# A change to a kernel

A Trainium2 kernel in raw Bass. Each change is traced through the code before it is run; then its result is given, and at the end why.

## The inputs

The reference program's inputs, by name, type and shape:

~~~text
x: float32 [6250, 256]
src: int32 [206250]
dst: int32 [206250]
L0_gnn_W: float32 [256, 64]
L0_gnn_Wl: float32 [4, 64]
L0_gnn_Wr: float32 [4, 64]
L0_gnn_b: float32 [64]
L0_mix_t: float32 [4]
L0_mix_w_qkv: float32 [256, 384]
L0_mix_mem_kv: float32 [2, 4, 32, 4]
L0_mix_w_out: float32 [128, 256]
L0_mix_b_out: float32 [256]
L0_mix_g_out: float32 [256]
L0_mix_g_pre: float32 [256]
L0_ffn_router_w: float32 [8, 256]
L0_ffn_w1: float32 [8, 256, 256]
L0_ffn_b1: float32 [8, 256]
L0_ffn_w2: float32 [8, 256, 256]
L0_ffn_b2: float32 [8, 256]
~~~

## The kernel

This version passes the check below. Parts that the changes do not touch are left out, as marked.

~~~python
import concourse.bass as bass
from concourse import mybir
from contextlib import ExitStack
ALU = mybir.AluOpType
ACT = mybir.ActivationFunctionType
AX = mybir.AxisListType
F32 = mybir.dt.float32
I32 = mybir.dt.int32
U32 = mybir.dt.uint32
P = 128
LN_EPS = 1e-5
TINY = 1e-12
ROW_BITS = 7
# ... lines 14 to 16 left out
def make_plan(levels):
    plan = []
# ... lines 19 to 26 left out
def inner(x, w, part):
    v = x[:, part[0]:part[1], :].rearrange("p t (g b l) -> p (t g) b l", b=2, l=w)
    return v[:, :, 0, :], v[:, :, 1, :]
# ... lines 30 to 32 left out
def outer(x, u, nb):
    n = nb // (2 * u) * (2 * u)
    pairs = []
# ... lines 36 to 43 left out
def enter_pairs(k, part, nb):
    top = ROW_BITS * 2
    if k < top:
        return [(lambda x, d=d: directed(x, 1 << (k - ROW_BITS - 1), 1, d, part), 2 * d - 1) for d in range(2)], None
    if k == top:
        last = nb - 1
        end = min(part[1], last)
        res = []
        for d in range(2):
            first = part[0] + (part[0] + d) % 2
            res.append((lambda x, s=first: tuple(x[:, s:end:2, c * 64:c * 64 + 64] for c in range(2)), 2 * d - 1))
        if part[1] == nb:
            res.append((lambda x: tuple(x[:, last:nb, c * 64:c * 64 + 64] for c in range(2)), 1))
        return res, None
    if k == top + 1:
        def pick(x, d):
            v = x[:, 0:12, :].rearrange("p (q d b) m -> p q d b m", d=2, b=2)
            return v[:, :, d, 0, :], v[:, :, d, 1, :]
        return [(lambda x, d=d: pick(x, d), 2 * d - 1) for d in range(2)], (12, 13, 1)
    if k == top + 2:
        return [(lambda x, q=q: (x[:, 4 * q:4 * q + 2, :], x[:, 4 * q + 2:4 * q + 4, :]), 1 if q == 1 else -1)
                for q in range(3)], (12, 13, 1)
    if k == top + 3:
        return [(lambda x: (x[:, 0:4, :], x[:, 4:8, :]), -1), (lambda x: (x[:, 8:9, :], x[:, 12:13, :]), 1)], (9, 12, -1)
    return [(lambda x: (x[:, 0:5, :], x[:, 8:13, :]), 1)], (5, 8, -1)
def run(eng, n, unroll, head, body):
    end = head + (n - head) // unroll * unroll
    for i in range(head):
        body(i, i % unroll)
    if end > head:
        with eng.Fori(0, (end - head) // unroll) as turn:
            for u in range(unroll):
                body(turn * unroll + (head + u), (head + u) % unroll)
    for i in range(end, n):
        body(i, i % unroll)
def after(eng, sem, i, lag, per=1):
    if isinstance(i, int) and i < lag:
        return
    eng.wait_ge(sem, (i - lag + 1) * per)
def bcast(ap, axis, n):
    v = ap.unsqueeze(axis)
    shape = list(v.shape)
    shape[axis] = n
    return v.broadcast_to(shape)
def gps_layer(nc, x, src, dst, W, Wl, Wr, gnn_b, w_qkv, mem_kv, w_out, b_out, g_out, g_pre,
              router_w, w1, b1, w2, b2, out):
    N, D = x.shape
    E = src.shape[0]
    HD, C = Wl.shape
    _, MH, MD, MEM = mem_kv.shape
    HID = MH * MD
    NE, _, F = w1.shape
    T = -(-N // P)
    TAIL = N - (T - 1) * P
    SCALE = float(MD) ** -0.5
    KC = D // P
    TS = 7
    NS = T // TS
    HALFT = TS * P // 2
    assert T == TS * NS and HID == P and D == HD * C and F == D
    BLK = P * P
    NB = -(-E // BLK)
    LEVELS = (NB * BLK - 1).bit_length()
# ... lines 107 to 110 left out
    HALVES = ((0, 8), (8, NB))
    GT = 2
    GE = GT * P
    RING = 8
    HOTS = 8
    NG = (E + T * (GE - 1)) // GE
    GW = C + HD
    RW = D + HD
    GC = -(-NG // P)
    assert RING % HOTS == 0 and NB * BLK - E >= GE
    plan = make_plan(LEVELS)
    enters = [(n, s) for n, s in enumerate(plan) if s[0] == "enter"]
# ... lines 123 to 126 left out
    with ExitStack() as ctx:
        def sb(name, shape, dt=F32):
            return ctx.enter_context(nc.sbuf_tensor(name, shape, dt))
        def sem(name):
            return ctx.enter_context(nc.semaphore(name))
        ps = ctx.enter_context(nc.psum_tensor("ps", [P, 8, 512], F32))
        ident = sb("ident", [P, P])
        ones = sb("ones", [P, P])
# ... lines 135 to 140 left out
        base = sb("base", [P, T, D])
# ... lines 142 to 144 left out
        rsc = sb("rsc", [P, T])
        tmpT = sb("tmpT", [P, T])
        el_all = sb("el_all", [P, T, HD + 1])
        big = sb("big", [P, T * RW])
        kv = big[:, 0:T * 2 * HID].rearrange("p (t c) -> p t c", t=T)
        att = big[:, 0:T * D].rearrange("p (t c) -> p t c", t=T)
        acc = big[:, :].rearrange("p (t c) -> p t c", t=T)
        n_sort = NB * P
        A_Q, A_TB = 0, T * HID
        A_E = A_TB + T * GW
        A_K = A_E + 2 * n_sort
# ... lines 156 to 162 left out
        arena = sb("arena", [P, max(A_END1, A_END2)])
        q_all = arena[:, A_Q:A_TB].rearrange("p (t c) -> p t c", t=T)
        tb = arena[:, A_TB:A_E].rearrange("p (t c) -> p t c", t=T)
        src_i = arena[:, A_E:A_E + n_sort].bitcast(I32).rearrange("p (t l) -> p t l", t=NB)
        dst_i = arena[:, A_E + n_sort:A_K].bitcast(I32).rearrange("p (t l) -> p t l", t=NB)
        pair = arena[:, A_E:A_K].rearrange("p (t l c) -> p t l c", t=NB, c=2)
        keys = [arena[:, A_K + i * n_sort:A_K + (i + 1) * n_sort].rearrange("p (t l) -> p t l", t=NB) for i in range(2)]
        right = arena[:, A_K + 2 * n_sort:A_END1].rearrange("p (t l) -> p t l", t=NB)
        w1_s = arena[:, A_W1:A_W2].rearrange("p (e k f) -> p e k f", e=NE, k=KC)
        w2_s = arena[:, A_W2:A_Y].rearrange("p (e k f) -> p e k f", e=NE, k=KC)
        yT = [arena[:, A_Y + i * KC * TS * P:A_Y + (i + 1) * KC * TS * P].rearrange("p (k n) -> p k n", k=KC) for i in range(2)]
        hT = [arena[:, A_H + i * KC * TS * P:A_H + (i + 1) * KC * TS * P].rearrange("p (k n) -> p k n", k=KC) for i in range(2)]
        low = arena[:, A_X:A_X + TS * D].rearrange("p (t c) -> p t c", t=TS)
        mid = arena[:, A_X + TS * D:A_END2].rearrange("p (t c) -> p t c", t=TS)
        spare = arena[:, A_END1:A_END2]
        stats = spare[:, 0:T * 6].rearrange("p (t s) -> p t s", t=T)
# ... lines 179 to 184 stand in the diff
        CQ = GW + HD
        wlr = sb("wlr", [2 * HD, C])
        wlrT = sb("wlrT", [C, 2 * HD])
        gpre_t = sb("gpre_t", [P, KC])
        wout_s = sb("wout_s", [P, D])
        rows_b = sb("rows_b", [P, 2, D])
        gnnb_t = sb("gnnb_t", [P, C])
        mk_t = sb("mk_t", [P, 2, MEM])
        rw_s = sb("rw_s", [NE, D])
        rwT = sb("rwT", [P, KC, NE])
        b1_t = sb("b1_t", [P, NE, KC])
        b2_s = sb("b2_s", [NE, D])
        xn = [sb(f"xn{i}", [P, D]) for i in range(2)]
        xnT = [sb(f"xnT{i}", [P, KC, P]) for i in range(2)]
        kmx = sb("kmx", [P, 4])
        kmaxp = sb("kmaxp", [P, P])
        kdiag, kmaxb = xn[1][:, 0:P], xn[1][:, P:2 * P]
        mexp = sb("mexp", [P, MEM])
        memT = sb("memT", [MEM, 2, P])
        ctxm = sb("ctxm", [P, P])
        mixw = sb("mixw", [P, D])
        qst = sb("qst", [P, 2, T * MH])
        qT = xnT[0][:, 0, :], xnT[1][:, 0, :]
        sq = xn[0]
        ss = sb("ss", [P, T])
        cnt = sb("cnt", [P, T])
# ... lines 211 to 216 left out
        nthr = sb("nthr", [P, T])
# ... lines 218 to 238 left out
        combT = arena[0:NE, A_X:A_X + TS * P].rearrange("p (t n) -> p t n", t=TS)
        turned = ps[:, 0:4, :].rearrange("p a (b m) -> p (a b) m", m=P)[:, 0:NB, :]
        s_const = sem("s_const")
        s_pad = sem("s_pad")
        s_w = sem("s_w")
        s_xl = sem("s_xl")
        s_edges = sem("s_edges")
        s_step = sem("s_step")
        s_once = sem("s_once")
        s_aonce = sem("s_aonce")
        s_xn = sem("s_xn")
# ... lines 250 to 256 stand in the diff
        s_ksub = sem("s_ksub")
        s_kexp = sem("s_kexp")
        s_qTp = sem("s_qTp")
        s_qT = sem("s_qT")
        s_mixp = sem("s_mixp")
        s_arow = sem("s_arow")
        s_afin = sem("s_afin")
        s_key = sem("s_key")
        s_cnt = sem("s_cnt")
        s_turned = sem("s_turned")
        s_right = sem("s_right")
# ... lines 268 to 270 left out
        s_zero = sem("s_zero")
        s_kd = [sem(f"s_kd{i}") for i in range(RING)]
        s_gat = [sem(f"s_gat{i}") for i in range(RING)]
# ... lines 274 to 297 left out
        at = {}
        def sl(i, n=1):
            return slice(i, i + n) if isinstance(i, int) else bass.ds(i, n)
# ... lines 301 to 318 left out
        def _(dve):
            n = [0]
            def step(ins, name=None):
                ins.then_inc(s_step, 1)
                n[0] += 1
                if name:
                    at[name] = n[0]
                dve.wait_ge(s_step, n[0])
# ... lines 327 to 334 left out
            dve.wait_ge(s_once, 1)
# ... lines 336 to 344 left out
            for k in range(KC):
                step(dve.tensor_scalar(wcat[:, k, CQ:], wcat[:, k, CQ:], gpre_t[:, k:k + 1], None, ALU.mult))
            dve.wait_ge(s_once, 2)
            step(dve.tensor_copy(wcat[:, :, C:CQ], ps[:, 5, 0:KC * 2 * HD].rearrange("p (k h) -> p k h", k=KC)), "wcat")
            dve.wait_ge(s_xl, 16 * 5)
            for t in range(T):
                ins = dve.bn_stats(stats[:, t, :], base[:, t, :])
            step(ins)
            for t in range(T):
                ins = dve.bn_aggr(mv[:, t, :], stats[:, t, :])
            step(ins, "mv")
            dve.wait_ge(s_aonce, 1)
            step(dve.reciprocal(rstd[:, :], tmpT[:, :]))
            step(dve.scalar_tensor_tensor(out=nmr[:, :], in0=mv[:, :, 0], scalar=-1.0, in1=rstd[:, :], op0=ALU.mult, op1=ALU.mult), "nmr")
            step(dve.tensor_tensor(tmpT[:, :], mv[:, :, 1], rstd[:, :], ALU.mult))
            step(dve.tensor_tensor(tmpT[:, :], tmpT[:, :], rstd[:, :], ALU.mult), "norm2")
            dve.wait_ge(s_aonce, 2)
# ... lines 362 to 438 stand in the diff
            m, cur, done, entries = 1, 0, [1, 1], 0
            for kind, side, k, j in plan:
                a, b = keys[cur], keys[1 - cur]
                if (k, j) == (ROW_BITS, ROW_BITS - 1):
                    dve.wait_ge(s_key, m)
                    dve.tensor_scalar(b, a, sign7[:, 0:1], None, ALU.mult).then_inc(s_key, 1)
                    m += 1
                    done, cur = [m, m], 1 - cur
                    a, b = b, a
                if kind == "plain" and j >= 2 * ROW_BITS:
                    dve.wait_ge(s_key, m)
                    reads, lone = outer(a, 1 << (j - 2 * ROW_BITS), NB)
                    for (al, ah), (bl, bh) in zip(reads, outer(b, 1 << (j - 2 * ROW_BITS), NB)[0]):
                        dve.tensor_tensor(bl, al, ah, ALU.min).then_inc(s_key, 1)
                        dve.tensor_tensor(bh, al, ah, ALU.max).then_inc(s_key, 1)
                        m += 2
                    dve.tensor_copy(b[:, lone[0]:lone[1], :], a[:, lone[0]:lone[1], :]).then_inc(s_key, 1)
                    m += 1
                    done = [m, m]
                elif kind == "plain":
                    w = 1 << (j if side == "A" else j - ROW_BITS)
                    for h, part in enumerate(HALVES):
                        dve.wait_ge(s_key, done[h])
# ... lines 462 to 465 left out
                        for (al, ah), (bl, bh), up in views:
                            dve.tensor_tensor(bl, al, ah, ALU.min if up else ALU.max).then_inc(s_key, 1)
                            dve.tensor_tensor(bh, al, ah, ALU.max if up else ALU.min).then_inc(s_key, 1)
                            m += 2
                        done[h] = m
                else:
                    parts = ((0, NB),) if side == "B" and k > 2 * ROW_BITS else HALVES
                    for h, part in enumerate(parts):
                        entries += 1
                        dve.wait_ge(s_right, entries)
                        pairs, lone = enter_pairs(k, part, NB) if side == "B" else ([(lambda v: inner(v, P // 2, part), 0)], None)
                        for pick, sign in pairs:
                            left, rite, (bl, bh) = pick(turned)[0], pick(right)[1], pick(b)
                            for o_, op in ((bl, ALU.min), (bh, ALU.max)):
                                if sign == 0:
                                    dve.tensor_tensor(o_, left, rite, op).then_inc(s_key, 1)
                                else:
                                    x0, x1 = (left, rite) if sign > 0 else (rite, left)
                                    dve.scalar_tensor_tensor(out=o_, in0=x0, scalar=-1.0, in1=x1, op0=ALU.mult, op1=op).then_inc(s_key, 1)
                                m += 1
                        if lone:
                            dve.tensor_scalar(b[:, lone[0]:lone[1], :], turned[:, lone[0]:lone[1], :], float(lone[2]), None, ALU.mult).then_inc(s_key, 1)
                            m += 1
                        done[h] = m
                    if len(parts) == 1:
# ... lines 491 to 497 stand in the diff
            step(dve.tensor_scalar(gtab[:, 1, :], gtab[:, 0, :], float(GE - 1), None, ALU.add))
            step(dve.tensor_copy(gtab[:, 2, :].bitcast(I32), gtab[:, 1, :]))
            step(dve.tensor_scalar(gtab[:, 3, :].bitcast(I32), gtab[:, 2, :].bitcast(I32), GE.bit_length() - 1, None, ALU.logical_shift_right))
            step(dve.tensor_copy(gtab[:, 1, :], gtab[:, 3, :].bitcast(I32)))
            step(dve.tensor_tensor_scan(gtab[:, 2, :], ones[:, 0:T], gtab[:, 1, :], 0.0, ALU.mult, ALU.add))
            step(dve.tensor_copy(rowf[:, :], row_i[:, :]))
            step(dve.tensor_scalar(gidx[:, :], lane[:, 0:GC], rowf[:, 0:1], None, ALU.add))
            before = gsel[:, :, :]
            step(dve.tensor_tensor(before, bcast(gtab[:, 2, :], 1, GC), bcast(gidx[:, :], 2, T), ALU.is_le))
            step(dve.tensor_reduce(gsum[:, 0, :], before, AX.X, ALU.add))
            step(dve.tensor_tensor(before, before, bcast(gtab[:, 1, :], 1, GC), ALU.mult))
            step(dve.tensor_reduce(gsum[:, 1, :], before, AX.X, ALU.add))
            step(dve.tensor_tensor(before, bcast(gtab[:, 2, :], 1, GC), bcast(gidx[:, :], 2, T), ALU.is_le))
            step(dve.tensor_tensor(before, before, bcast(gtab[:, 0, :], 1, GC), ALU.mult))
            step(dve.tensor_reduce(gsum[:, 2, :], before, AX.X, ALU.add))
            step(dve.tensor_tensor(gidx[:, :], gidx[:, :], gsum[:, 1, :], ALU.subtract))
            step(dve.scalar_tensor_tensor(out=gsum[:, 2, :], in0=gidx[:, :], scalar=float(GE), in1=gsum[:, 2, :], op0=ALU.mult, op1=ALU.add))
            step(dve.tensor_scalar(gsum[:, 2, :], gsum[:, 2, :], float(E), 2.0, ALU.min, ALU.mult))
            step(dve.tensor_scalar(gsum[:, 0, :], gsum[:, 0, :], float(T - 1), None, ALU.min))
            step(dve.tensor_copy(gout[:, 0, :], gsum[:, 2, :]))
            step(dve.tensor_copy(gout[:, 1, :], gsum[:, 0, :]))
            step(dve.tensor_scalar(gsum[:, 3, :], gsum[:, 0, :], -float(P), None, ALU.mult), "groups")
            dve.wait_ge(s_key, m)
            dve.wait_ge(s_cnt, T)
            res, tmp = keys[cur], keys[1 - cur]
# ... lines 523 to 529 stand in the diff
                par = u % 2
                zz = [zed[par][:, k_, :].rearrange("p (c h) -> p c h", c=GT) for k_ in range(3)]
                pz = ps[:, 2 + par, 0:GT * (HD + 1)].rearrange("p (c h) -> p c h", c=GT)
                if part == 0:
                    dve.wait_ge(s_el, g + 1)
                    dve.wait_ge(s_gat[u], gathered(g, u))
                    dve.tensor_tensor(zz[0], pz[:, :, 0:HD], gat[u][:, :, C:GW], ALU.add).then_inc(s_z, 1)
                if part == 1:
                    dve.wait_ge(s_z, g * 3 + 1)
                    dve.scalar_tensor_tensor(out=zz[1], in0=zz[0], scalar=0.2, in1=zz[0], op0=ALU.mult, op1=ALU.max).then_inc(s_z, 1)
                if part == 2:
                    dve.wait_ge(s_z, g * 3 + 2)
                    dve.tensor_tensor(zz[2], pz[:, :, HD:HD + 1].broadcast_to([P, GT, HD]), zz[1], ALU.min).then_inc(s_z, 1)
            def one_hot(g, u):
                dve.wait_ge(s_loc, g + 1)
                after(dve, s_agg, g, HOTS)
                dve.tensor_tensor(hot[u % HOTS][:, :, :], bcast(lane[:, :], 1, GT), bcast(loc[u % 2][:, :], 2, P), ALU.is_equal).then_inc(s_hot, 1)
            def weigh(g, u):
                par = u % 2
                dve.wait_ge(s_e, g + 1)
                e4 = bcast(wx[par][:, :, D:RW], 3, C)
                x4 = bcast(gat[u][:, :, 0:C], 2, HD)
# ... lines 552 to 557 stand in the diff
                now = g if isinstance(g, int) else NG // 2
                thinks = 2 <= now < NG + 2
                if u == 0:
                    home[0] = blocks_of(dve, 1, g)
                if thinks:
                    logit(g - 2, (u - 2) % RING, 0)
                if now < NG:
                    one_hot(g, u)
                if thinks:
                    logit(g - 2, (u - 2) % RING, 1)
                if 5 <= now < NG + 5:
                    add_up(g - 5, (u - 5) % 2, home[0][u])
                if thinks:
                    logit(g - 2, (u - 2) % RING, 2)
                if 3 <= now < NG + 3:
                    weigh(g - 3, (u - 3) % RING)
            run(dve, NG, RING, RING, group)
# ... lines 575 to 596 left out
                    did(dve.tensor_tensor(m3, m3, bcast(gnnb_t[:, :], 1, TS * HD), ALU.add), st, "bias")
# ... lines 598 to 664 left out
        def _(pe):
# ... lines 666 to 678 left out
            pe.transpose(small[:, o:o + KC], gpre_r[:, :], ident[0:KC, 0:KC]).then_inc(s_once, 1)
            pe.wait_ge(s_step, at["small"])
            for k in range(KC):
                ins = pe.matmul(ps[:, 5, k * 2 * HD:(k + 1) * 2 * HD], wT[:, k, :], wlrT[:, :], start=True, stop=True)
            ins.then_inc(s_once, 1)
            pe.wait_ge(s_step, at["wcat"])
            def turn_x(i, u):
                pe.wait_ge(s_xn, i + 1)
                after(pe, s_xT, i, 2)
                for k in range(KC):
                    ins = pe.transpose(ps[:, 4 + u, k * P:k * P + P], xn[u][:, k * P:k * P + P], ident[:, :])
                ins.then_inc(s_xTp, 1)
            def project(i, u):
                pe.wait_ge(s_xT, i + 1)
                after(pe, s_kv, i, 2)
                for k in range(KC):
                    ins = pe.matmul(ps[:, 6 + u, 0:CQ + 3 * HID], xnT[u][:, k, :], wcat[:, k, :], start=(k == 0), stop=(k == KC - 1))
                ins.then_inc(s_proj, 1)
            def tile(i, u):
                turn_x(i, u)
                if not (isinstance(i, int) and i == 0):
# ... lines 700 to 705 stand in the diff
            pe.matmul(ps[:, 1, 0:P], ones[:, :], kdiag[:, :], start=True, stop=True).then_inc(s_once, 1)
            pe.wait_ge(s_aonce, 3)
            pe.transpose(ps[0:MEM, 2, 0:P], mexp[:, :], ident[:, :])
            pe.transpose(ps[0:MEM, 2, P:2 * P], mk_t[:, 1, :], ident[:, :]).then_inc(s_once, 1)
            for t in range(T):
                if t % TS == 0:
                    pe.wait_ge(s_kexp, t // TS + 1)
                r = slice(0, P if t < T - 1 else TAIL)
                pe.matmul(ps[:, 3, 0:HID], kv[r, t, HID:2 * HID], kv[r, t, 0:HID], start=(t == 0), stop=False)
                pe.matmul(ps[:, 4, 0:1], kv[r, t, 0:HID], ones[r, 0:1], start=(t == 0), stop=False)
            pe.wait_ge(s_step, at["memT"])
            pe.matmul(ps[:, 3, 0:HID], memT[:, 1, :], memT[:, 0, :], start=False, stop=True)
            pe.matmul(ps[:, 4, 0:1], memT[:, 0, :], ones[0:MEM, 0:1], start=False, stop=True).then_inc(s_once, 1)
            pe.wait_ge(s_step, at["ctxm"])
            pe.matmul(ps[:, 5, 0:D], ctxm[:, :], wout_s[:, :], start=True, stop=True).then_inc(s_once, 1)
            pe.wait_ge(s_step, at["mixw"])
            pe.wait_ge(s_step, at["q"])
            def turn_q(i, u):
                after(pe, s_qT, i, 2)
                pe.transpose(ps[:, 6 + u:7 + u, 0:P], q_all[:, i, :] if isinstance(i, int) else q_all[:, sl(i), :], ident[:, :]).then_inc(s_qTp, 1)
            def mix(i, u):
                pe.wait_ge(s_qT, i + 1)
                after(pe, s_arow, i, 2)
                pe.matmul(ps[:, u, 0:D], qT[u], mixw[:, :], start=True, stop=True).then_inc(s_mixp, 1)
            for t in range(T):
                turn_q(t, t % 2)
# ... lines 732 to 746 stand in the diff
                pe.wait_ge(s_hot, g + 1)
                after(pe, s_hT, g, 2)
                for c in range(GT):
                    ins = pe.transpose(ps[:, par, c * P:c * P + P], hot[u % HOTS][:, c, :], ident[:, :])
                ins.then_inc(s_hTp, 1)
            def aggregate(g, u):
                par = u % 2
                pe.wait_ge(s_wx, g + 1)
                after(pe, s_acc, g, 2)
# ... lines 756 to 759 left out
            def spread_el(g, u, b):
                par = u % 2
                pe.wait_ge(s_hT, g + 1)
                after(pe, s_z, g, 2, 3)
# ... lines 764 to 767 left out
            def group(g, u):
                now = g if isinstance(g, int) else NG // 2
# ... lines 770 to 844 left out
            run(pe, NS - 1, 2, 2, lambda st, par: supertile(st, par))
            supertile(NS - 1, (NS - 1) % 2, True)
        @block.scalar
        def _(act):
            act.wait_ge(s_step, at["mv"])
            act.activation(tmpT[:, :], mv[:, :, 1], ACT.Sqrt, bias=eps_t[:, 0:1]).then_inc(s_aonce, 1)
            act.wait_ge(s_step, at["norm2"])
            act.activation(tmpT[:, :], tmpT[:, :], ACT.Sqrt, scale=float(D)).then_inc(s_aonce, 1)
            act.wait_ge(s_step, at["rsc"])
            def normalise(i, u):
                after(act, s_xTp, i, 2)
# ... lines 856 to 871 stand in the diff
                act.wait_ge(s_ksub, c + 1)
                kc = kv[:, TS * c:TS * c + TS, 0:HID]
                act.activation(kc, kc, ACT.Exp).then_inc(s_kexp, 1)
            act.wait_ge(s_step, at["qsub"])
            act.activation(q_all[:, :, :], q_all[:, :, :], ACT.Exp).then_inc(s_aonce, 1)
            def copy_qT(i, u):
                act.wait_ge(s_qTp, i + 1)
                after(act, s_mixp, i, 2)
                act.activation(qT[u], ps[:, 6 + u, 0:P], ACT.Copy).then_inc(s_qT, 1)
# ... lines 881 to 903 stand in the diff
            for e in range(NE):
                act.dma_start(w1_s[:, e, :, :], w1[e].rearrange("(k p) f -> p k f", p=P)).then_inc(s_ew, 16)
                act.dma_start(w2_s[:, e, :, :], w2[e].rearrange("(k p) f -> p k f", p=P)).then_inc(s_ew, 16)
            def weights(g, u):
                par = u % 2
                act.wait_ge(s_z, g * 3 + 3)
                after(act, s_agg, g, 2)
                act.activation(wx[par][:, :, D:RW], zed[par][:, 2, :].rearrange("p (c h) -> p c h", c=GT), ACT.Exp).then_inc(s_e, 1)
            def copy_hot(g, u):
                par = u % 2
                act.wait_ge(s_hTp, g + 1)
                after(act, s_el, g, 2)
                act.activation(hotT[par][:, :, :], ps[:, par, 0:GT * P].rearrange("p (c n) -> p c n", c=GT), ACT.Copy).then_inc(s_hT, 1)
            def locate(g, u):
                act.wait_ge(s_kd[u], loaded(g, u))
                after(act, s_hot, g, 2)
                act.activation(loc[u % 2][:, :], kd[u][:, :, 0], ACT.Identity, bias=bases[:, sl(g)]).then_inc(s_loc, 1)
            def group(g, u):
                now = g if isinstance(g, int) else NG // 2
# ... lines 923 to 958 left out
            def gelus(st, par, e):
# ... lines 960 to 962 left out
                for f in range(KC):
                    for c in range(2):
                        act.wait_ge(s_h, (st * NE + e) * 4 + f * 2 + c + 1)
                        act.activation(hT[e % 2][:, f, c * HALFT:(c + 1) * HALFT], ps[:, f * 2 + c, 0:HALFT], ACT.Gelu,
                                       bias=b1_t[:, e, f:f + 1]).then_inc(s_g, 1)
# ... lines 968 to 979 left out
            supertile(NS - 1, (NS - 1) % 2, True)
        @block.gpsimd
        def _(pool):
            pool.memset(src_i[:, NB - 1, :], PAD_NODE).then_inc(s_pad, 1)
            pool.memset(dst_i[:, NB - 1, :], 0).then_inc(s_pad, 1)
            pool.memset(trow[:, :], 0).then_inc(s_pad, 1)
            pool.memset(base[:, T - 1, :], 0.0).then_inc(s_pad, 1)
            pool.memset(ident[:, :], 0.0).then_inc(s_pad, 1)
            pool.memset(ones[:, :], 1.0).then_inc(s_const, 1)
            pool.iota(lane_i[:, :], [[1, P]], base=0, channel_multiplier=0).then_inc(s_const, 1)
            pool.iota(row_i[:, :], [[1, 1]], base=0, channel_multiplier=GC).then_inc(s_const, 1)
            pool.wait_ge(s_pad, 5)
            pool.affine_select(out=ident[:, :], in_=ident[:, :], compare_op=ALU.not_equal, fill=1.0, base=0,
                               pattern=[[-1, P]], channel_multiplier=1).then_inc(s_const, 1)
            def add_x(i, u):
                pool.wait_ge(s_xn, i + 1)
# ... lines 996 to 1003 stand in the diff
                after(pool, s_wx, g, RING)
                pool.sem_inc(s_carry_pool, 1)
# ... lines 1006 to 1011 stand in the diff
                tok = base[:, sl(st * TS, TS), :]
                pool.tensor_tensor(tok, tok, mid, ALU.add).then_inc(s_yin, 1)
            run(pool, NS, 2, 2, seed)
        @block.sync
        def _(sp):
            loads = [(wcat[:, k, 0:C], W[k * P:k * P + P, :]) for k in range(KC)]
            loads += [(wcat[:, k, CQ:], w_qkv[k * P:k * P + P, :]) for k in range(KC)]
            loads += [(wlr[0:HD, :], Wr), (wlr[HD:2 * HD, :], Wl), (rw_s[:, :], router_w), (wout_s[:, :], w_out), (b2_s[:, :], b2)]
            loads += [(b1_r[:, :], b1.rearrange("e (k p) -> (e k) p", p=P)), (gpre_r[:, :], g_pre.rearrange("(k p) -> k p", p=P))]
            loads += [(mk_t[:, a, :], mem_kv[a].rearrange("h d m -> (h d) m")) for a in range(2)]
            for dst_, src_ in loads:
                sp.dma_start(dst_, src_).then_inc(s_w, 16)
            sp.dma_start(rows_b[:, 0, :], b_out.partition_broadcast(P)).then_inc(s_w, 16)
            sp.dma_start(rows_b[:, 1, :], g_out.partition_broadcast(P)).then_inc(s_w, 16)
            sp.dma_start(gnnb_t[:, :], gnn_b.partition_broadcast(P)).then_inc(s_w, 16)
            sp.wait_ge(s_pad, 5)
            xm = x[0:(T - 1) * P, :].rearrange("(t p) c -> p t c", p=P)
            for c in range(4):
                sp.dma_start(base[:, 12 * c:12 * c + 12, :], xm[:, 12 * c:12 * c + 12, :]).then_inc(s_xl, 16)
            sp.dma_start(base[0:TAIL, T - 1, :], x[(T - 1) * P:N, :]).then_inc(s_xl, 16)
            for buf, d in ((src_i, src), (dst_i, dst)):
# ... lines 1033 to 1039 stand in the diff
            sp.dma_start(bases_d.rearrange("(p c) -> p c", c=GC), gsum[:, 3, :]).then_inc(s_gtd, 16)
            sp.wait_ge(s_gtd, 32)
            sp.dma_start(trow[0:1, 0:P * GC], groups_d[0:1, :]).then_inc(s_row, 16)
            sp.dma_start(trow[1:2, DLAG:DLAG + P * GC], groups_d[1:2, :]).then_inc(s_row, 16)
            sp.dma_start(trow[2:3, PLAG:PLAG + P * GC], groups_d[1:2, :]).then_inc(s_row, 16)
            sp.dma_start(bases[:, :], bases_d.partition_broadcast(P)).then_inc(s_row, 16)
            sp.wait_ge(s_step, at["pair"])
            sp.dma_start(sorted_d.rearrange("(t m c) -> m t c", m=P, c=2 * P), pair.rearrange("p t l c -> p t (l c)")).then_inc(s_srt, 16)
            sp.wait_ge(s_srt, 16)
            sp.wait_ge(s_row, 64)
            def load_group(g, u):
                first = sp.value_load(trow[0:1, sl(g)], min_val=0, max_val=E * 2)
                if not (isinstance(g, int) and g < RING):
                    sp.wait_ge(s_loc, g - RING + 1)
                    sp.wait_ge(s_gat[u], gathered(g, u) - 16 * GT)
                    sp.sem_inc(s_carry_sp, 1)
# ... lines 1056 to 1058 left out
            def store(st, par):
                sp.wait_ge(s_moe, (st + 1) * (NE * NU))
                rows = out[0:(T - 1) * P, :].rearrange("(t p) c -> p t c", p=P)
                if isinstance(st, int) and st == NS - 1:
                    sp.dma_start(rows[:, TS * st:T - 1, :], base[:, TS * st:T - 1, :]).then_inc(s_out[par], 16)
                    sp.dma_start(out[(T - 1) * P:N, :], base[0:TAIL, T - 1, :]).then_inc(s_out[par], 16)
                else:
                    sp.dma_start(rows[:, sl(st * TS, TS), :], base[:, sl(st * TS, TS), :]).then_inc(s_out[par], 16)
            run(sp, NS - 1, 2, 2, store)
            store(NS - 1, (NS - 1) % 2)
            sp.wait_ge(s_out[0], 16 * ((NS + 1) // 2 + 1))
            sp.wait_ge(s_out[1], 16 * (NS // 2))
# ... lines 1071 to 1090 left out
~~~

## The check

Each version is built for the chip and then run in the instruction-level simulator with its race detector on. The run must end, and the outputs must be finite and agree with the reference within bounds. A version can fail by a data race, a semaphore race, a deadlock, NaN or inf, wrong values, a read of memory that it has not written, or a refusal by the build. The simulator fills memory that was never written with NaN and refuses most reads of bytes that still belong to an earlier tile.

## Change 1, to the kernel above

~~~diff
--- before.py
+++ after.py
@@ -179,6 +179,7 @@
         wT = spare[0:C, T * 6:T * 6 + KC * P].rearrange("p (k n) -> p k n", k=KC)
         b1_r = spare[0:NE * KC, T * 6 + KC * P:T * 6 + (KC + 1) * P]
         gpre_r = spare[0:KC, T * 6 + (KC + 1) * P:T * 6 + (KC + 2) * P]
+        junk = spare[:, 0:NB * P // 2].bitcast(mybir.dt.bfloat16).rearrange("p (t l) -> p t l", t=NB)
         bases = spare[:, 0:P * GC]
         assert P * GC <= A_END2 - A_END1 and A_G + GT * (RING * GW + (HOTS + 2) * P + 2 * RW) <= A_END1
         wcat = sb("wcat", [P, KC, GW + HD + 3 * HID])
@@ -250,7 +251,6 @@
         s_xTp = sem("s_xTp")
         s_xT = sem("s_xT")
         s_proj = sem("s_proj")
-        s_q = sem("s_q")
         s_kv = sem("s_kv")
         s_base = sem("s_base")
         s_tab = sem("s_tab")
@@ -362,77 +362,6 @@
             step(dve.tensor_scalar(tmpT[:, :], tmpT[:, :], TINY, None, ALU.max))
             step(dve.reciprocal(rsc[:, :], tmpT[:, :]))
             step(dve.tensor_scalar(rsc[:, :], rsc[:, :], float(D) ** 0.5, None, ALU.mult), "rsc")
-            def copy_xT(i, u):
-                dve.wait_ge(s_xTp, i + 1)
-                after(dve, s_proj, i, 2)
-                dve.tensor_copy(xnT[u][:, :, :], ps[:, 4 + u, 0:D].rearrange("p (k n) -> p k n", k=KC)).then_inc(s_xT, 1)
-            def store_q(i, u):
-                dve.wait_ge(s_proj, i + 1)
-                dve.tensor_copy(tb[:, sl(i), :], ps[:, 6 + u:7 + u, 0:GW])
-                dve.tensor_copy(el_all[:, sl(i), 0:HD], ps[:, 6 + u:7 + u, GW:CQ])
-                dve.tensor_scalar(q_all[:, sl(i), :], ps[:, 6 + u:7 + u, CQ:CQ + HID], rsc[:, sl(i)], None, ALU.mult).then_inc(s_q, 1)
-            def project(i, u):
-                copy_xT(i, u)
-                if not (isinstance(i, int) and i == 0):
-                    store_q(i - 1, 1 - u)
-            run(dve, T, 2, 2, project)
-            store_q(T - 1, (T - 1) % 2)
-            dve.wait_ge(s_kv, T)
-            dve.wait_ge(s_q, T)
-            step(dve.tensor_reduce(kmaxp[:, :], kv[:, 0:T - 1, 0:HID].rearrange("p t c -> p c t"), AX.X, ALU.max))
-            step(dve.tensor_tensor(kmaxp[0:TAIL, :], kmaxp[0:TAIL, :], kv[0:TAIL, T - 1, 0:HID], ALU.max), "kmaxp")
-            dve.wait_ge(s_once, 3)
-            step(dve.tensor_reduce(kmx[:, 0:1], ps[:, 0, 0:P], AX.X, ALU.max))
-            step(dve.tensor_reduce(kmx[:, 1:2], mk_t[:, 0, :], AX.X, ALU.max))
-            step(dve.tensor_tensor(kmx[:, 0:1], kmx[:, 0:1], kmx[:, 1:2], ALU.max))
-            step(dve.tensor_scalar(kmx[:, 2:3], kmx[:, 0:1], -1.0, None, ALU.mult), "nkmx")
-            dve.wait_ge(s_base, T)
-            step(dve.tensor_scalar(kdiag[:, :], ident[:, :], kmx[:, 0:1], None, ALU.mult), "kdiag")
-            dve.wait_ge(s_once, 4)
-            step(dve.tensor_copy(kmaxb[:, :], ps[:, 1, 0:P]))
-            for c in range(NS):
-                kc = kv[:, TS * c:TS * c + TS, 0:HID]
-                dve.tensor_tensor(kc, kc, bcast(kmaxb[:, :], 1, TS), ALU.subtract).then_inc(s_ksub, 1)
-            q4 = q_all[:, :, :].rearrange("p t (h d) -> p (t h) d", h=MH)
-            step(dve.tensor_reduce(qst[:, 0, :], q4, AX.X, ALU.max))
-            step(dve.tensor_tensor(q4, q4, bcast(qst[:, 0, :], 2, MD), ALU.subtract), "qsub")
-            dve.wait_ge(s_aonce, 4)
-            step(dve.tensor_reduce(qst[:, 0, :], q4, AX.X, ALU.add))
-            step(dve.reciprocal(qst[:, 1, :], qst[:, 0, :]))
-            step(dve.tensor_tensor(q4, q4, bcast(qst[:, 1, :], 2, MD), ALU.mult), "q")
-            dve.wait_ge(s_once, 5)
-            step(dve.tensor_copy(memT[:, :, :], ps[0:MEM, 2, 0:2 * P].rearrange("p (a n) -> p a n", a=2)), "memT")
-            dve.wait_ge(s_once, 6)
-            for h in range(MH):
-                r = slice(h * MD, h * MD + MD)
-                ins = dve.tensor_scalar(ctxm[r, r], ps[r, 3, r], SCALE, None, ALU.mult)
-            step(ins)
-            step(dve.reciprocal(kmx[:, 3:4], ps[:, 4, 0:1]), "ctxm")
-            dve.wait_ge(s_once, 7)
-            step(dve.tensor_scalar(mixw[:, :], ps[:, 5, 0:D], kmx[:, 3:4], None, ALU.mult), "mixw")
-            def att_row(i, u):
-                dve.wait_ge(s_mixp, i + 1)
-                dve.tensor_tensor(att[:, sl(i), :], ps[:, u:u + 1, 0:D], rows_b[:, 0:1, :], ALU.add).then_inc(s_arow, 1)
-            run(dve, T, 2, 2, att_row)
-            dve.wait_ge(s_arow, T)
-            for t in range(T):
-                if t:
-                    dve.wait_ge(s_step, n[0])
-                ins = dve.tensor_tensor_reduce(sq[:, :], att[:, t, :], att[:, t, :], 1.0, 0.0, ALU.mult, ALU.add, ss[:, t:t + 1])
-                ins.then_inc(s_step, 1)
-                n[0] += 1
-            at["ss"] = n[0]
-            dve.wait_ge(s_aonce, 5)
-            step(dve.tensor_scalar(ss[:, :], ss[:, :], TINY, None, ALU.max))
-            step(dve.reciprocal(tmpT[:, :], ss[:, :]))
-            step(dve.tensor_scalar(tmpT[:, :], tmpT[:, :], float(D) ** 0.5, None, ALU.mult))
-            def scale_row(i, u):
-                dve.scalar_tensor_tensor(out=att[:, sl(i), :], in0=att[:, sl(i), :], scalar=tmpT[:, sl(i)],
-                                         in1=rows_b[:, 1:2, :], op0=ALU.mult, op1=ALU.mult).then_inc(s_afin, 1)
-            run(dve, T, 7, 0, scale_row)
-            dve.wait_ge(s_afin, T)
-            dve.wait_ge(s_base, T)
-            step(dve.tensor_tensor(base[:, :, :], base[:, :, :], att, ALU.add), "att")
             dve.wait_ge(s_edges, 96)
             step(dve.tensor_scalar(right.bitcast(I32), src_i, NODE_BITS, KEY_BASE, ALU.logical_shift_left, ALU.bitwise_or))
             dve.tensor_tensor(keys[0].bitcast(I32), right.bitcast(I32), dst_i, ALU.bitwise_or).then_inc(s_key, 1)
@@ -491,7 +420,7 @@
                         done = [m, m]
                 cur = 1 - cur
                 at[(kind, side, k, j)] = (list(done), cur)
-            dve.wait_ge(s_once, 8)
+            dve.wait_ge(s_once, 3)
             step(dve.tensor_scalar(starts[:, 0:T], ps[:, 5, 0:T], -0.5, NB * BLK * 0.5, ALU.mult, ALU.add))
             step(dve.memset(starts[:, T:T + 1], float(E)))
             step(dve.tensor_tensor(gtab[:, 0, :], starts[:, 1:T + 1], starts[:, 0:T], ALU.subtract))
@@ -523,7 +452,61 @@
             step(dve.tensor_scalar(tmp.bitcast(I32), res.bitcast(I32), NODE_BITS, PAD_NODE, ALU.logical_shift_right, ALU.bitwise_and))
             step(dve.tensor_scalar(pair[:, :, :, 1].bitcast(I32), res.bitcast(I32), PAD_NODE, None, ALU.bitwise_and))
             step(dve.tensor_copy(pair[:, :, :, 0], tmp.bitcast(I32)), "pair")
-            dve.wait_ge(s_zero, 1)
+            dve.wait_ge(s_kv, T)
+            step(dve.tensor_reduce(kmaxp[:, :], kv[:, 0:T - 1, 0:HID].rearrange("p t c -> p c t"), AX.X, ALU.max))
+            step(dve.tensor_tensor(kmaxp[0:TAIL, :], kmaxp[0:TAIL, :], kv[0:TAIL, T - 1, 0:HID], ALU.max), "kmaxp")
+            dve.wait_ge(s_once, 4)
+            step(dve.tensor_reduce(kmx[:, 0:1], ps[:, 0, 0:P], AX.X, ALU.max))
+            step(dve.tensor_reduce(kmx[:, 1:2], mk_t[:, 0, :], AX.X, ALU.max))
+            step(dve.tensor_tensor(kmx[:, 0:1], kmx[:, 0:1], kmx[:, 1:2], ALU.max))
+            step(dve.tensor_scalar(kmx[:, 2:3], kmx[:, 0:1], -1.0, None, ALU.mult), "nkmx")
+            dve.wait_ge(s_base, T)
+            step(dve.tensor_scalar(kdiag[:, :], ident[:, :], kmx[:, 0:1], None, ALU.mult), "kdiag")
+            dve.wait_ge(s_once, 5)
+            step(dve.tensor_copy(kmaxb[:, :], ps[:, 1, 0:P]))
+            for c in range(NS):
+                kc = kv[:, TS * c:TS * c + TS, 0:HID]
+                dve.tensor_tensor(kc, kc, bcast(kmaxb[:, :], 1, TS), ALU.subtract).then_inc(s_ksub, 1)
+            q4 = q_all[:, :, :].rearrange("p t (h d) -> p (t h) d", h=MH)
+            step(dve.tensor_reduce(qst[:, 0, :], q4, AX.X, ALU.max))
+            step(dve.tensor_tensor(q4, q4, bcast(qst[:, 0, :], 2, MD), ALU.subtract), "qsub")
+            dve.wait_ge(s_aonce, 4)
+            step(dve.tensor_reduce(qst[:, 0, :], q4, AX.X, ALU.add))
+            step(dve.reciprocal(qst[:, 1, :], qst[:, 0, :]))
+            step(dve.tensor_tensor(q4, q4, bcast(qst[:, 1, :], 2, MD), ALU.mult), "q")
+            dve.wait_ge(s_once, 6)
+            step(dve.tensor_copy(memT[:, :, :], ps[0:MEM, 2, 0:2 * P].rearrange("p (a n) -> p a n", a=2)), "memT")
+            dve.wait_ge(s_once, 7)
+            for h in range(MH):
+                r = slice(h * MD, h * MD + MD)
+                ins = dve.tensor_scalar(ctxm[r, r], ps[r, 3, r], SCALE, None, ALU.mult)
+            step(ins)
+            step(dve.reciprocal(kmx[:, 3:4], ps[:, 4, 0:1]), "ctxm")
+            dve.wait_ge(s_once, 8)
+            step(dve.tensor_scalar(mixw[:, :], ps[:, 5, 0:D], kmx[:, 3:4], None, ALU.mult), "mixw")
+            def att_row(i, u):
+                dve.wait_ge(s_mixp, i + 1)
+                dve.tensor_tensor(att[:, sl(i), :], ps[:, u:u + 1, 0:D], rows_b[:, 0:1, :], ALU.add).then_inc(s_arow, 1)
+            run(dve, T, 2, 2, att_row)
+            dve.wait_ge(s_arow, T)
+            for t in range(T):
+                if t:
+                    dve.wait_ge(s_step, n[0])
+                ins = dve.tensor_tensor_reduce(sq[:, :], att[:, t, :], att[:, t, :], 1.0, 0.0, ALU.mult, ALU.add, ss[:, t:t + 1])
+                ins.then_inc(s_step, 1)
+                n[0] += 1
+            at["ss"] = n[0]
+            dve.wait_ge(s_aonce, 5)
+            step(dve.tensor_scalar(ss[:, :], ss[:, :], TINY, None, ALU.max))
+            step(dve.reciprocal(tmpT[:, :], ss[:, :]))
+            step(dve.tensor_scalar(tmpT[:, :], tmpT[:, :], float(D) ** 0.5, None, ALU.mult))
+            def scale_row(i, u):
+                dve.scalar_tensor_tensor(out=att[:, sl(i), :], in0=att[:, sl(i), :], scalar=tmpT[:, sl(i)],
+                                         in1=rows_b[:, 1:2, :], op0=ALU.mult, op1=ALU.mult).then_inc(s_afin, 1)
+            run(dve, T, 7, 0, scale_row)
+            dve.wait_ge(s_afin, T)
+            dve.wait_ge(s_base, T)
+            step(dve.tensor_tensor(base[:, :, :], base[:, :, :], att, ALU.add), "att")
             dve.wait_ge(s_row, 64)
             home = [None]
             def logit(g, u, part):
@@ -552,6 +535,8 @@
                 dve.tensor_tensor(wx[par][:, :, 0:D].rearrange("p c (h d) -> p c h d", h=HD), x4, e4, ALU.mult).then_inc(s_wx, 1)
             def add_up(g, par, b):
                 dve.wait_ge(s_agg, g + 1)
+                if isinstance(g, int) and g == 0:
+                    dve.wait_ge(s_zero, 1)
                 after(dve, s_acc, g, 1)
                 dve.tensor_tensor(acc[:, bass.ds(b, 1), :], ps[:, 4 + par:5 + par, 0:RW], acc[:, bass.ds(b, 1), :], ALU.add).then_inc(s_acc, 1)
             def group(g, u):
@@ -700,6 +685,15 @@
                     project(i - 1, 1 - u)
             run(pe, T, 2, 4, tile)
             project(T - 1, (T - 1) % 2)
+            for i, (_, side, k, j) in enters:
+                done, cur = at[plan[i - 1]]
+                for h, part in enumerate(HALVES):
+                    pe.wait_ge(s_key, done[h])
+                    for t in range(*part):
+                        ins = pe.transpose(turned[:, t, :], keys[cur][:, t, :], ident[:, :])
+                    ins.then_inc(s_turned, 1)
+            pe.wait_ge(s_cnt, T)
+            pe.matmul(ps[:, 5, 0:T], ones[:, :], cnt[:, :], start=True, stop=True).then_inc(s_once, 1)
             pe.wait_ge(s_step, at["kmaxp"])
             pe.transpose(ps[:, 0, 0:P], kmaxp[:, :], ident[:, :]).then_inc(s_once, 1)
             pe.wait_ge(s_step, at["kdiag"])
@@ -732,15 +726,6 @@
                 if t:
                     mix(t - 1, (t - 1) % 2)
             mix(T - 1, (T - 1) % 2)
-            for i, (_, side, k, j) in enters:
-                done, cur = at[plan[i - 1]]
-                for h, part in enumerate(HALVES):
-                    pe.wait_ge(s_key, done[h])
-                    for t in range(*part):
-                        ins = pe.transpose(turned[:, t, :], keys[cur][:, t, :], ident[:, :])
-                    ins.then_inc(s_turned, 1)
-            pe.wait_ge(s_cnt, T)
-            pe.matmul(ps[:, 5, 0:T], ones[:, :], cnt[:, :], start=True, stop=True).then_inc(s_once, 1)
             pe.wait_ge(s_row, 64)
             def turn_hot(g, u):
                 par = u % 2
@@ -856,16 +841,47 @@
                 after(act, s_base, i, 2)
                 act.activation(xn[u][:, :], base[:, i, :] if isinstance(i, int) else base[:, sl(i), :].rearrange("p a c -> p (a c)"),
                                ACT.Identity, bias=nmr[:, sl(i)], scale=rstd[:, sl(i)]).then_inc(s_xn, 1)
-            def store_kv(i, u):
-                act.wait_ge(s_q, i + 1)
-                act.activation(kv[:, sl(i), :], ps[:, 6 + u:7 + u, CQ + HID:CQ + 3 * HID], ACT.Copy, scale=rsc[:, sl(i)]).then_inc(s_kv, 1)
+            def copy_xT(i, u):
+                act.wait_ge(s_xTp, i + 1)
+                after(act, s_proj, i, 2)
+                act.activation(xnT[u][:, :, :], ps[:, 4 + u, 0:D].rearrange("p (k n) -> p k n", k=KC), ACT.Copy).then_inc(s_xT, 1)
+            def store(i, u):
+                act.wait_ge(s_proj, i + 1)
+                proj = ps[:, 6 + u:7 + u, :]
+                act.activation(tb[:, sl(i), :], proj[:, :, 0:GW], ACT.Copy)
+                act.activation(el_all[:, sl(i), 0:HD], proj[:, :, GW:CQ], ACT.Copy)
+                act.activation(q_all[:, sl(i), :], proj[:, :, CQ:CQ + HID], ACT.Copy, scale=rsc[:, sl(i)])
+                act.activation(kv[:, sl(i), :], proj[:, :, CQ + HID:CQ + 3 * HID], ACT.Copy, scale=rsc[:, sl(i)]).then_inc(s_kv, 1)
             def tile(i, u):
-                normalise(i, u)
-                if not (isinstance(i, int) and i < 2):
-                    store_kv(i - 2, u)
+                now = i if isinstance(i, int) else T // 2
+                if now < T:
+                    normalise(i, u)
+                if 1 <= now < T + 1:
+                    copy_xT(i - 1, 1 - u)
+                if 2 <= now:
+                    store(i - 2, u)
             run(act, T, 2, 2, tile)
-            store_kv(T - 2, (T - 2) % 2)
-            store_kv(T - 1, (T - 1) % 2)
+            tile(T, T % 2)
+            tile(T + 1, (T + 1) % 2)
+            def count_sources(blocks):
+                for b in blocks:
+                    if b:
+                        act.wait_ge(s_cnt, b)
+                    act.activation(junk, src_i, ACT.Sign, bias=nthr[:, b:b + 1], accum_out=cnt[:, b:b + 1]).then_inc(s_cnt, 1)
+            act.wait_ge(s_edges, 96)
+            turns = 0
+            share = -(-T // (len(enters) // 2))
+            for i, (_, side, k, j) in enters:
+                parts = ((0, NB),) if side == "B" and k > 2 * ROW_BITS else HALVES
+                for part in parts:
+                    turns += 2 // len(parts)
+                    act.wait_ge(s_turned, turns)
+                    pairs = enter_pairs(k, part, NB)[0] if side == "B" else [(lambda v: inner(v, P // 2, part), 0)]
+                    for pick, _ in pairs:
+                        ins = act.activation(pick(right)[1], pick(turned)[1], ACT.Copy)
+                    ins.then_inc(s_right, 1)
+                if side == "A":
+                    count_sources(range(i // 2 * share, min(T, (i // 2 + 1) * share)))
             act.wait_ge(s_step, at["nkmx"])
             act.activation(mexp[:, :], mk_t[:, 0, :], ACT.Exp, bias=kmx[:, 2:3]).then_inc(s_aonce, 1)
             for c in range(NS):
@@ -881,23 +897,6 @@
             run(act, T, 2, 2, copy_qT)
             act.wait_ge(s_step, at["ss"])
             act.activation(ss[:, :], ss[:, :], ACT.Sqrt).then_inc(s_aonce, 1)
-            act.wait_ge(s_edges, 96)
-            act.wait_ge(s_qTp, T)
-            for b in range(T):
-                if b >= 2:
-                    act.wait_ge(s_cnt, b - 1)
-                junk = arena[:, (b % 2) * n_sort:(b % 2 + 1) * n_sort].rearrange("p (t l) -> p t l", t=NB)
-                act.activation(junk, src_i, ACT.Sign, bias=nthr[:, b:b + 1], accum_out=cnt[:, b:b + 1]).then_inc(s_cnt, 1)
-            turns = 0
-            for i, (_, side, k, j) in enters:
-                parts = ((0, NB),) if side == "B" and k > 2 * ROW_BITS else HALVES
-                for part in parts:
-                    turns += 2 // len(parts)
-                    act.wait_ge(s_turned, turns)
-                    pairs = enter_pairs(k, part, NB)[0] if side == "B" else [(lambda v: inner(v, P // 2, part), 0)]
-                    for pick, _ in pairs:
-                        ins = act.activation(pick(right)[1], pick(turned)[1], ACT.Copy)
-                    ins.then_inc(s_right, 1)
             act.wait_ge(s_srt, 16)
             act.wait_ge(s_tab, 16)
             act.wait_ge(s_step, at["pair"])
@@ -996,8 +995,6 @@
                 b = base[:, sl(i), :]
                 pool.tensor_tensor(b, b, xn[u][:, :].unsqueeze(1), ALU.add).then_inc(s_base, 1)
             run(pool, T, 2, 2, add_x)
-            pool.wait_ge(s_step, at["att"])
-            pool.memset(big[:, :], 0.0).then_inc(s_zero, 1)
             pool.wait_ge(s_tab, 16)
             def gather(g, u):
                 pool.wait_ge(s_kd[u], loaded(g, u))
@@ -1006,6 +1003,9 @@
                 for c in range(GT):
                     pool.indirect_dma_start(gat[u][:, c, :], None, table_d,
                                             bass.IndirectOffsetOnAxis(ap=kd[u][:, c, 1:2].bitcast(I32), axis=0)).then_inc(s_gat[u], 16)
+                if isinstance(g, int) and g == RING - 1:
+                    pool.wait_ge(s_step, at["att"])
+                    pool.memset(big[:, :], 0.0).then_inc(s_zero, 1)
             run(pool, NG, RING, RING, gather)
             def seed(st, par):
                 pool.wait_ge(s_pa, count(PA, st, "y"))
@@ -1033,7 +1033,7 @@
                 sp.dma_start(buf[:, 0:NB - 1, :], d[0:FULL].rearrange("(t m l) -> m t l", m=P, l=P)).then_inc(s_edges, 16)
                 sp.dma_start(buf[0:ROWS, NB - 1, :], d[FULL:FULL + ROWS * P].rearrange("(m l) -> m l", l=P)).then_inc(s_edges, 16)
                 sp.dma_start(buf[ROWS:ROWS + 1, NB - 1, 0:REST], d[FULL + ROWS * P:E].rearrange("(m l) -> m l", m=1)).then_inc(s_edges, 16)
-            sp.wait_ge(s_q, T)
+            sp.wait_ge(s_kv, T)
             sp.dma_start(table_d.rearrange("(t p) c -> p t c", p=P), tb).then_inc(s_tab, 16)
             sp.wait_ge(s_step, at["groups"])
             sp.dma_start(groups_d.rearrange("a (p c) -> p a c", c=GC), gout[:, :, :]).then_inc(s_gtd, 16)
~~~

### Trace

1. Hunks in order.
 - `junk` is added: bf16 view of `spare[:, 0:NB * P // 2]`, sharing words with `stats`, `wT`, `b1_r`, `gpre_r`, `bases`.
 - Semaphore `s_q` is removed.
 - Vector: `copy_xT` and `store_q` leave; the attention block moves from before the sort to after "pair"; the `s_once` thresholds are renumbered; the wait on `s_zero` moves into `add_up`.
 - Tensor: the sort transposes (banks 0-3 through `turned`) and the `cnt` matmul (bank 5) move ahead of "kmaxp".
 - Scalar: gains `copy_xT`, `store` (`tb`, `el_all`, `q_all`, `kv`) and `count_sources`; the sort copies move ahead of the wait at "nkmx"; the old counting loop leaves.
 - GpSimd: memset of `big` moves into `gather` at `g == RING - 1`.
 - Sync: the table store waits `s_kv` instead of `s_q`.

2. Sizes. `base` is loaded as 4 chunks of 12 tiles plus a tail, so T = 49. `enter_pairs` uses tiles 0 to 12, so NB = 13, and LEVELS = (13·16384 − 1).bit_length() = 18. `junk` takes 13·128/2 = 832 words. NB = 13 means E > 196608, so NG ≥ 816, GC ≥ 7, and `assert P * GC <= A_END2 - A_END1` gives at least 896 words in `spare`. It fits.

3. Could `junk` overwrite live bytes of `spare`? `wT` is last read by the matmuls before `s_once` 2, `gpre_r` by the transpose that precedes the wait at "small", and `stats` before "mv". Scalar's `count_sources` starts after "rsc". `bases` arrives after "groups", which follows `dve.wait_ge(s_once, 3)`, itself behind `pe.wait_ge(s_cnt, T)`. So the overlay is ordered.

4. Does the projection pipeline close? Trip 0: `normalise(0)`. Trip 1: `normalise(1)`, `copy_xT(0, 0)`. Trip 2: `normalise(2)`, `copy_xT(1, 1)` and `store(0, 0)`, which wants `s_proj` ≥ 1. Tensor issues `project(0)` after `turn_x(1)`, needing `s_xn` 2 and `s_xT` 1, both from trip 1. A middle trip i = 24: `store(22, 0)` wants `s_proj` 23, and `project(22)` wants `s_xT` 23 (copied on trip 23) and `s_kv` 21 (stored on trip 22). The ends: `tile(49, 1)` does `copy_xT(48, 0)` and `store(47, 1)`; `tile(50, 0)` does `store(48, 0)`. All 49 tiles are covered, parity is right, no cycle. Scalar reads PSUM and writes fp32 SBUF here, with `scale` a [P, 1] operand, all legal. Only the fourth write of `store` increments `s_kv`; the Trainium skill's PSUM page calls the ScalarE queue strict FIFO, and the increment sits on the last engine instruction.

5. Renumbered `s_once`. Tensor increments: 1 and 2 early, 3 for the count matmul, 4 `kmaxp`, 5 `kdiag`, 6 memory transposes, 7 context, 8 `mixw` product. Vector waits 3, 4, 5, 6, 7, 8 for exactly these.

6. Bank reuse at the new boundary. The count matmul writes bank 5, last read by `copy_xT` at odd tiles; the final `project` waits `s_xT` 49. `turned` in banks 0-3 does not meet projection banks 4-7. Bank 0 is rewritten only after "kmaxp", which follows "pair". No collision here.

7. Does `count_sources` produce 49 counts? Consumers: `pe.wait_ge(s_cnt, T)` and `dve.wait_ge(s_cnt, T)`. The only increments are now in `count_sources`, called under `if side == "A"` with `range(i // 2 * share, min(T, (i // 2 + 1) * share))`. `share = -(-T // (len(enters) // 2))` treats `i` as a running number of enters.

8. What is `i`? `enters = [(n, s) for n, s in enumerate(plan) if s[0] == "enter"]` stores the position in `plan`, not among the enters. The Tensor loop confirms it: `done, cur = at[plan[i - 1]]` takes the step before the enter. `make_plan` is left out, but `at[(kind, side, k, j)]` and the per-step body show one entry per (k, j).

9. Numbers. Merges k = 1 to 7 stay within a 128-word row (ROW_BITS = 7), giving 28 plain entries if counted one per step; the loop's own test `(k, j) == (ROW_BITS, ROW_BITS - 1)` shows those merges precede the crossings. The first B enter (k = 8, j = 7) is then at position 28 and the first A enter (j = 6) at 29. With k = 8 to 18 there are 22 enters, so `share` = ceil(49/11) = 5. At i = 29: `range(70, min(49, 75))` is `range(70, 49)`, empty. Later A enters lie further on and are empty too.

10. Does the finding depend on that exact layout? Full coverage would need the A enters to have `i // 2` = 0, 1, ..., so positions without plain entries between them. Yet after each A enter the plain steps j = 5 to 0 follow before the next B enter, so successive A enters lie at least eight positions apart. Even if the first began at 0, gaps would open, and the next nonempty range would start with `act.wait_ge(s_cnt, b)` on a count not reached.

11. Consequence. The sort copies themselves do not need `s_cnt`, so Scalar finishes the loop and stops at `act.wait_ge(s_step, at["nkmx"])`. Tensor stops at `pe.wait_ge(s_cnt, T)` with `s_cnt` = 0. Vector stops at `dve.wait_ge(s_once, 3)`, whose increment follows that Tensor wait. "nkmx" comes later on Vector. Nothing else raises `s_cnt`.

12. Remaining places. The delayed memset follows "att"; `add_up(0)` runs in head trip 5 with an integer index, so `s_zero` is waited once, and gathers 0 to 7 do not need it. The offset `A_G` is left out, so the overlap of early gathers with `q_all` cannot be settled; those gathers come after "groups" in any case.

13. Weighing. The missing counts are certain on every schedule and strike before the attention and gather phases. The forecast is that Tensor, Vector and Scalar wait for ever.

Verdict before the run: it deadlocks (chance of passing: 3 in 100).

### Result

The version deadlocked.

~~~text
DeadlockException: Deadlock detected!
simulate(): machine quiescent with 65 timeline(s) still parked — deadlock:
  core 0 I-1335: parked on SemWait { wait: SyncWait { sync_type: semaphore, id: 106, ant_name: Some("s_once"), wait_mode: sem_ge_imm, wait_value: Some(3), wait_reg: None }, receive_overhead_ns: 7 }
  core 0 I-4500: parked on SemWait { wait: SyncWait { sync_type: semaphore, id: 123, ant_name: Some("s_cnt"), wait_mode: sem_ge_imm, wait_value: Some(49), wait_reg: None }, receive_overhead_ns: 29 }
[cut]
~~~

## Trying a fix

Steps 7 to 11 found this. The printed waits match: Vector's `dve.wait_ge(s_once, 3)` and a wait for `s_cnt` 49, both starved because `i // 2 * share` takes a plan position for a merge number. A repair needs a count of A enters; the message is cut there.

~~~diff
--- before.py
+++ after.py
@@ -872,4 +872,5 @@
             turns = 0
             share = -(-T // (len(enters) // 2))
+            counted = 0
             for i, (_, side, k, j) in enters:
                 parts = ((0, NB),) if side == "B" and k > 2 * ROW_BITS else HALVES
@@ -882,5 +883,6 @@
                     ins.then_inc(s_right, 1)
                 if side == "A":
-                    count_sources(range(i // 2 * share, min(T, (i // 2 + 1) * share)))
+                    count_sources(range(counted, min(T, counted + share)))
+                    counted += share
             act.wait_ge(s_step, at["nkmx"])
             act.activation(mexp[:, :], mk_t[:, 0, :], ACT.Exp, bias=kmx[:, 2:3]).then_inc(s_aonce, 1)
~~~

Eleven A enters with a share of 5 give the ranges 0 to 4 up to 45 to 48, and an empty last one: 49 increments, in order, each waiting only for the one before. The Tensor wait and the third `s_once` then follow. The remaining risk is what the deadlock hid: chiefly the left-out offset `A_G`, since early gathers now run beside attention's use of `q_all`. The printed size assertion makes a place behind `A_K` likely, so passing is favoured. Chance of passing: 87 in 100.

The patched version passed the check.

The run confirms that the counts now reach 49 and that nothing the deadlock hid fails the check (simulator only, not run on a chip). The patch cures the fault and gives up nothing: counting stays spread over the sort's merges. Numbering the enters with `enumerate(enters)` and halving that number would serve as well. The forecast's place for `A_G` was a guess at left-out lines, which the run does not confirm.

## Why change 1 failed

A wait is met only if all the increments it asks for are issued, which follows from the code. The Trainium skill's hang-debugging page lists unsatisfiable semaphore waits as a kernel-level cause of hangs, so a chip would hang as well (not run). Before the change, a plain `for b in range(T)` issued every count, whatever the plan's layout.

The trace in hindsight. The forecast was right, by the real cause. Step 8 decided it, and step 9 turned it into numbers, which hold when recounted: 29 // 2 = 14, so the first side-A range runs from 70 to min(49, 75).

Steps 9 and 10 rest on the left-out `make_plan`, inferred as one entry per (k, j). Step 3 did not trace the last read of `b1_r`, and step 12 left the `A_G` overlap open. The repair touches neither, and the patched version passes, so neither fails the check in the simulator; where `A_G` lies stays unknown.

To carry over. When a loop that raises a semaphore is split into batches inside another loop, check whether the batch index is an ordinal or a position in a larger list, and add up the batches against the count that the waits demand.
